# A change to a kernel

A Trainium2 kernel in Tile. Each change is traced through the code before it is run; then its result is given, and at the end why.

## The inputs

From the reference program:

~~~python
kernel_name = 'mk_conv_preact_d4_conv_nhwc128_a823c6'
~~~

The reference program's inputs, by name, type and shape:

~~~text
x: float32 [4, 56, 56, 128]
L0_conv_wq: float32 [128, 128]
L0_conv_bq: float32 [128]
L0_conv_wk: float32 [128, 128]
L0_conv_bk: float32 [128]
L0_conv_wv: float32 [128, 128]
L0_conv_bv: float32 [128]
L0_conv_wo: float32 [128, 128]
L0_conv_bo: float32 [128]
L0_conv_w1: float32 [128, 512]
L0_conv_b1: float32 [512]
L0_conv_w2: float32 [512, 128]
L0_conv_b2: float32 [128]
L0_conv_g1: float32 [128]
L0_conv_be1: float32 [128]
L0_conv_g2: float32 [128]
L0_conv_be2: float32 [128]
L1_conv_w_in: float32 [128, 512]
L1_conv_conv_w: float32 [3, 3, 1, 256]
L1_conv_conv_b: float32 [256]
L1_conv_w_xproj: float32 [256, 40]
L1_conv_w_dt: float32 [8, 256]
L1_conv_b_dt: float32 [256]
L1_conv_A_log: float32 [256, 16]
L1_conv_D_param: float32 [256]
L1_conv_ln_w: float32 [256]
L1_conv_ln_b: float32 [256]
L1_conv_w_out: float32 [256, 128]
L2_conv_kernel: float32 [3, 3, 128, 128]
L2_conv_bias: float32 [128]
L2_conv_offset_w: float32 [3, 3, 128, 18]
L2_conv_offset_b: float32 [18]
L3_conv_wq: float32 [128, 128]
L3_conv_bq: float32 [128]
L3_conv_wk: float32 [128, 128]
L3_conv_bk: float32 [128]
L3_conv_wv: float32 [128, 128]
L3_conv_bv: float32 [128]
L3_conv_wo: float32 [128, 128]
L3_conv_bo: float32 [128]
L3_conv_w1: float32 [128, 512]
L3_conv_b1: float32 [512]
L3_conv_w2: float32 [512, 128]
L3_conv_b2: float32 [128]
L3_conv_g1: float32 [128]
L3_conv_be1: float32 [128]
L3_conv_g2: float32 [128]
L3_conv_be2: float32 [128]
~~~

## The kernel

This version passes the check below. Parts that the changes do not touch are left out, as marked.

~~~python
import math
from contextlib import ExitStack
import numpy as np
import concourse.bass as bass
import concourse.tile as tile
from concourse import mybir
from concourse._compat import with_exitstack
F32 = mybir.dt.float32
F32R = mybir.dt.float32r
I32 = mybir.dt.int32
AF = mybir.ActivationFunctionType
ALU = mybir.AluOpType
AX = mybir.AxisListType
PSUM = bass.MemoryType.PSUM
DRAM = bass.MemoryType.DRAM
P = 128
HW = 56
L = HW * HW
CH = 448
NCK = L // CH
NH = 4
DK = P // NH
SCALE = 1.0 / math.sqrt(DK)
WS = 7
SHIFT = 3
NWIN = HW // WS
# ... lines 27 to 31 left out
QB = 112
NTB = L // QB
LP = NKB * KB
MW = 512
KW = L // MW * MW
NST = 16
SC = 224
TB = 28
# ... lines 40 to 44 left out
NX = DTR + 2 * NST
KK = 9
TR = HW + 2
def _swin_cols():
    return [("wq", 128), ("wk", 128), ("wv", 128), ("wo", 128),
            ("w1", 512), ("w2", 512), ("b1", 4), ("bq", 1), ("bk", 1),
            ("bv", 1), ("bo", 1), ("b2", 1), ("g1", 1), ("be1", 1), ("g2", 1), ("be2", 1)]
COLS = {
    "C": [("ident", 128), ("gmat", 128), ("center1", 128), ("center2", 128), ("others2", 128), ("ones1", 1), ("ones2", 1), ("lo", 1), ("dmask", TB), ("halves", HW), ("base", 2 * KK * NTB)],
    "L0": _swin_cols(),
    "L1": [("w_in", 512), ("w_xproj", 2 * NX), ("w_out", 256), ("conv_w", 18), ("conv_b", 2), ("b_dt", 2),
           ("A_log", 2 * NST), ("D", 2), ("ln_w", 2), ("ln_b", 2), ("w_dt", 256)],
    "L2": [("kernel", KK * 128), ("offset_w", KK * 18), ("bias", 1), ("offset_b", 1)],
    "L3": _swin_cols(),
}
def _offsets(cols):
    at, n = {}, 0
    for name, w in cols:
        at[name] = (n, w)
        n += w
    return at, n
class _Net:
    def __init__(self, ctx, tc, x, packs, out):
        self.tc, self.nc, self.x_in, self.out = tc, tc.nc, x, out
        self.B = x.shape[0]
        nc = self.nc
        wp = ctx.enter_context(tc.tile_pool(name="weights", bufs=1))
        self.keep = wp
        self.w = {}
        for i, (layer, cols) in enumerate(COLS.items()):
            at, n = _offsets(cols)
            t = wp.tile([P, n], F32, tag=f"w_{layer}", name=f"w_{layer}")
            (nc.sync if i % 2 == 0 else nc.scalar).dma_start(t, packs[layer])
            self.w[layer] = {name: t[:, o : o + k] for name, (o, k) in at.items()}
        c = self.w["C"]
        self.ident, self.gmat = c["ident"], c["gmat"]
        self.ones = {1: c["ones1"], 2: c["ones2"]}
        self.center = {1: (c["center1"],), 2: (c["center2"], c["others2"])}
        self.sel = wp.tile([P, KB], F32R, tag="sel", name="sel")
        nc.vector.memset(self.sel.bitcast(F32), 0.0)
        for h in range(NH):
            nc.vector.memset(self.sel[h * DK : h * DK + 2, :].bitcast(F32), 1.0)
        self.ident2 = wp.tile([64 + NX, NX], F32R, tag="ident2", name="ident2")
        nc.vector.memset(self.ident2.bitcast(F32), 0.0)
        for k in (0, 64):
            nc.vector.tensor_copy(self.ident2[k : k + NX, :], self.ident[:NX, :NX])
        self.one32 = wp.tile([P, DK], F32, tag="one32", name="one32")
        nc.vector.memset(self.one32, 1.0)
# ... lines 93 to 104 stand in the diff
        nc.tensor.matmul(pm[:, 0:1], lhsT=self.gmat, rhs=mv[:, 0:1], start=True, stop=True)
        mean = sb.tile([P, 1], F32, tag="gn_mean", name="gn_mean")
        nc.vector.tensor_copy(mean, pm[:, 0:1])
        dv = sb.tile([P, 1], F32, tag="gn_dv", name="gn_dv")
        nc.vector.tensor_sub(dv, mv[:, 0:1], mean)
        nc.vector.scalar_tensor_tensor(dv, dv, dv, mv[:, 1:2], ALU.mult, ALU.add)
        pv = ps.tile([P, 512], F32, tag="mm", name="gn_pv")
        nc.tensor.matmul(pv[:, 0:1], lhsT=self.gmat, rhs=dv, start=True, stop=True)
        rstd = sb.tile([P, 1], F32, tag="gn_rstd", name="gn_rstd")
        nc.scalar.activation(rstd, pv[:, 0:1], AF.Sqrt, bias=self.eps)
        nc.vector.reciprocal(rstd, rstd)
        return mean, rstd
    def gn_apply(self, out, x, gn):
        self.nc.vector.tensor_scalar(out, x, gn[0], gn[1], ALU.subtract, ALU.mult)
    def ln_center(self, xs, bank):
        n, wd = len(xs), xs[0].shape[-1]
        pcs = []
        for j in range(n):
            pcs.append(bank("ln_pc"))
            for i in range(n):
                self.nc.tensor.matmul(pcs[j][:, :wd], lhsT=self.center[n][i != j], rhs=xs[i], start=(i == 0), stop=(i == n - 1))
        return pcs
    def ln_spread(self, sq, bank, sb):
        nc, n, k = self.nc, sq.shape[1], sq.shape[2] // QB
        pv = bank("ln_pv")
        for i in range(k):
            for j in range(n):
                nc.tensor.matmul(pv[:QB, i : i + 1], lhsT=sq[:, j, i * QB : (i + 1) * QB], rhs=self.ones[n][:, 0:1], start=(j == 0), stop=(j == n - 1))
        rs = sb.tile([QB, k], F32, tag="ln_rs", name="ln_rs")
        nc.scalar.activation(rs, pv[:QB, :k], AF.Sqrt, bias=self.eps[:QB])
        nc.vector.reciprocal(rs, rs)
        return rs
    def ln_rows(self, dst, rs, bank):
        nc, k = self.nc, rs.shape[1]
        pb = bank("ln_pb")
# ... lines 140 to 156 stand in the diff
        with self.tc.tile_pool(name=f"prep_{layer}", bufs=1, space=PSUM) as ps:
            p = ps.tile([P, 512], F32, tag="mm", name="prep")
            nc.tensor.matmul(p[:, 0:1], lhsT=w["wo"], rhs=w["bv"], start=True, stop=True)
            nc.vector.tensor_add(boe, p[:, 0:1], w["bo"])
        w["boe"] = boe
    def window_pieces(self, wi):
        r0 = wi * WS + SHIFT
        cut = min(WS, HW - r0)
        rows = [(0, cut, r0)] + ([(cut, WS, 0)] if cut < WS else [])
        cc = HW - ((NWIN - 1) * WS + SHIFT)
        cols = [(0, NWIN - 1, 0, WS, SHIFT), (NWIN - 1, NWIN, 0, cc, HW - cc), (NWIN - 1, NWIN, cc, WS, 0)]
        for ra, rb, y in rows:
            for wa, wb, ca, cb, xx in cols:
                yield (slice(wa, wb), slice(ra, rb), slice(ca, cb)), (y, y + rb - ra, xx, (wb - wa) * (cb - ca), cb - ca)
# ... lines 171 to 173 left out
    def windows(self, layer, x, x1, gn, sb, bank):
        nc, w = self.nc, self.w[layer]
        img = x.rearrange("p (h w) -> p h w", w=HW)
        img1 = x1.rearrange("p (h w) -> p h w", w=HW)
        n1, ng = WS * WS, NPR * NH
        order = [(wi + 3) % NWIN for wi in range(NWIN)]
        tile_of = lambda name, shape: [sb.tile([P] + shape, F32, tag=f"{name}{i}", name=f"{name}{i}", bufs=1) for i in range(2)]
        xw, qp = tile_of("xw", [NWIN, 64]), tile_of("qp", [NPR, 3, 64])
        kb, pz = tile_of("kb", [NWIN, NH, n1]), tile_of("pz", [ng, 2, 64])
        later = {}
        def keep(name, t, shape):
            later[name, t] = sb.tile([P] + shape, F32, tag=name, name=name)
            return later[name, t]
        def tokens(t):
# ... lines 188 to 190 left out
            for (a, r, c), at in self.window_pieces(order[t]):
                (nc.vector if t < 2 else nc.gpsimd).tensor_scalar(xv[:, a, r, c], self.piece(img, at), gn[0], gn[1], ALU.subtract, ALU.mult)
            if t < 2:
                for z in (qp, kb, pz):
# ... lines 195 to 199 left out
        def queries(t):
            pq = later.pop(("q", t))[:, :BAND].rearrange("p (r j k) -> p r j k", j=2, k=n1)
            for j in range(2):
                nc.scalar.activation(qp[t % 2][:, :, 2 * j, :n1], pq[:, :, j, :], AF.Identity, bias=w["bq"])
        def keys(t):
            pk = later.pop(("k", t))[:, :BAND].rearrange("p (w k) -> p w k", k=n1)
            for h in range(NH):
                rows = slice(h * DK, (h + 1) * DK)
                nc.scalar.activation(kb[t % 2][rows, :, h, :], pk[rows], AF.Identity, bias=w["bk"][rows])
# ... lines 209 to 238 left out
        def turn(t):
            for r in range(NPR):
                pt = later["pt", t, r] = bank("pt")
                for h in range(NH):
                    nc.tensor.transpose(pt[:, h * P : (h + 1) * P], pz[t % 2][:, r * NH + h].rearrange("q j k -> q (j k)"), self.ident)
        def turned(t):
            at = keep("at", t, [NPR, NH * P])
            for r in range(NPR):
                nc.scalar.copy(at[:, r], later.pop(("pt", t, r)))
        def weigh(t):
            at, v = later.pop(("at", t)), later.pop(("v", t))
            po = bank("pwo")
            for r in range(NPR):
                for h in range(NH):
                    rows = slice(h * DK, (h + 1) * DK)
                    nc.tensor.matmul(po[rows, r * P : (r + 1) * P], lhsT=v[:, r * P + h * DK : r * P + (h + 1) * DK], rhs=at[:, r, h * P : (h + 1) * P], start=True, stop=True)
            nc.vector.tensor_copy(keep("o", t, [NWIN, n1]), po.rearrange("p (w k) -> p w k", k=64)[:, :, :n1])
        def out(t):
            py = bank("pwy")
            nc.tensor.matmul(py[:, :BAND], lhsT=w["wo"], rhs=later.pop(("o", t)).rearrange("p w k -> p (w k)"), start=True, stop=True)
            pyw = py[:, :BAND].rearrange("p (w r c) -> p w r c", r=WS, c=WS)
            for (a, r, c), at in self.window_pieces(order[t]):
                nc.scalar.activation(self.piece(img1, at), pyw[:, a, r, c], AF.Identity, bias=w["boe"])
        return dict(tokens=tokens, project=project, queries=queries, keys=keys, values=values, scores=scores,
                    exponentials=exponentials, normalize=normalize, turn=turn, turned=turned, weigh=weigh, out=out)
    def attention(self, layer, x, x1, oT, sb):
        nc, tc, w = self.nc, self.tc, self.w[layer]
        ks = sb.tile([P, LP], F32, tag="ks", name="ks")
        qs = sb.tile([P, LP], F32, tag="qs", name="qs")
        nm = sb.tile([P, L], F32R, tag="nm", name="nm")
        va = sb.tile([P, NKB, P], F32, tag="va", name="va")
        kl = sb.tile([P, NH, L - KW], F32, tag="kl", name="kl")
        nc.gpsimd.memset(ks[:, L:], 0.0)
        nc.gpsimd.memset(qs[:, L:], 0.0)
        def part(c):
            return slice(c * CH, (c + 1) * CH)
        def head(h):
            return slice(h * DK, (h + 1) * DK)
        blocks = [slice(q, min(L, q + P)) for q in range(0, L, P)]
        early = 4
        xn = oT
        with tc.manual_schedule():
            def maxima_of(i, tb):
                return tb.tile([P, NH, NCK], F32, tag="mx", name="mx", bufs=6)
            def maximum(i, h, kc, mx, bank, keys):
                q = blocks[i]
                n, m = q.stop - q.start, keys.stop - keys.start
                pm = bank("pm")
                nc.tensor.matmul(pm[:, :m], lhsT=qs[head(h), q.start : q.start + P], rhs=ks[head(h), keys], start=True, stop=True)
                nc.vector.tensor_reduce(mx[:n, h, kc : kc + 1], pm[:n, :m], AX.X, ALU.max)
            def maxima_out(i, mx, bank, tb):
                q = blocks[i]
                n = q.stop - q.start
                ng = tb.tile([P, NH], F32, tag="ng", name="ng")
                nc.vector.tensor_reduce(ng[:n], mx[:n], AX.X, ALU.max, negate=True)
                yield
                n4 = tb.tile([P, NH, DK], F32, tag="n4", name="n4")
                nc.scalar.copy(n4[:n], ng[:n, :, None].to_broadcast([n, NH, DK]))
                yield
                pt = bank("pmt")
                nc.tensor.transpose(pt[:, :n], n4[:n].rearrange("q h d -> q (h d)"), self.ident[:n, :n])
                hi = tb.tile([P, P], F32R, tag="hi", name="hi")
                nc.scalar.copy(hi[:, :n], pt[:, :n])
                nc.vector.scalar_tensor_tensor(nm[:, q], hi[:, :n].bitcast(F32), self.w["C"]["lo"], pt[:, :n], ALU.mult, ALU.add)
# ... lines 303 to 309 stand in the diff
                    (pc,) = self.ln_center([x1[:, part((c + 3) % NCK)]], bank)
                    sq = tb.tile([P, 2, CH], F32, tag="ln_sq", name="ln_sq")
                    nc.scalar.activation(sq[:, 0, :], pc[:, :CH], AF.Square)
                    ln[c] = pc, sq
                def spread(c):
                    ln[c] += (self.ln_spread(ln[c][1][:, 0:1, :], bank, tb),)
                def scale(c):
                    pc, sq, rs = ln[c]
                    self.ln_rows(sq[:, 1, :], rs, bank)
                    nc.vector.tensor_mul(sq[:, 0, :], pc[:, :CH], sq[:, 1, :])
                def shift(c):
                    nc.scalar.activation(xn[:, part(c)], ln.pop(c)[1][:, 0, :], AF.Identity, bias=w["be1"], scale=w["g1"])
                def inputs(c):
                    for n, dst in (("k", ks), ("q", qs)):
                        pq = bank("ap" + n)
                        nc.tensor.matmul(pq[:, :CH], lhsT=w["w" + n], rhs=xn[:, part(c)], start=True, stop=True)
                        nc.scalar.activation(dst[:, part(c)], pq[:, :CH], AF.Identity, bias=w["b" + n])
                    pv = bank("apv")
                    new = [k for k in range(NKB) if part(c).start < min(L, (k + 1) * KB) <= part(c).stop]
                    for i, k in enumerate(new):
                        nk = min(KB, L - k * KB)
                        nc.tensor.matmul(pv[:nk, i * P : (i + 1) * P], lhsT=xn[:, k * KB : k * KB + nk], rhs=w["wv"], start=True, stop=True)
                    n = len([k for k in new if (k + 1) * KB <= L])
                    nc.scalar.copy(va[:, new[0] : new[0] + n, :].rearrange("k b c -> k (b c)"), pv[:, : n * P])
                    if n < len(new):
                        nc.scalar.copy(va[: L - new[-1] * KB, new[-1], :], pv[: L - new[-1] * KB, n * P : (n + 1) * P])
                    there = lambda i: min(L, blocks[i].stop) <= part(c).stop
                    groups.extend((i, kc) for i in range(early) for kc in range(c + 1) if there(i) and (kc == c or blocks[i].stop > part(c).start))
                mx0 = [maxima_of(i, tb) for i in range(early)]
                groups = []
                def some():
                    if groups:
                        i, kc = groups.pop(0)
                        for h in range(NH):
                            maximum(i, h, kc, mx0[i], bank, part(kc))
                def do(name, t):
                    if name in of_windows:
                        if 0 <= t < NWIN:
                            of_windows[name](t)
                    elif 0 <= t < NCK:
                        {"center": center, "spread": spread, "scale": scale, "shift": shift, "inputs": inputs}[name](t)
                for name in ("tokens", "project", "queries", "keys", "values"):
                    do(name, 0)
                do("tokens", 1)
                for u in range(NWIN + 1):
                    if u != 1:
                        do("scores", u)
                    do("out", u - 1)
                    some()
                    do("tokens", u + 2)
                    if u != 1:
                        do("exponentials", u)
                    do("center", u - 2)
                    if u != 1:
                        do("normalize", u)
                    do("project", u + 1)
                    do("spread", u - 2)
                    do("queries", u + 1)
                    do("values", u + 1)
# ... lines 369 to 390 left out
            with tc.tile_pool(name="at_sb", bufs=2) as tb, tc.tile_pool(name="at_ps", bufs=2, space=PSUM) as ps:
                bank = lambda name: ps.tile([P, 512], F32, tag="mm", name=name, bufs=7)
                todo = [[(i, kc) for i in range(early, len(blocks)) for kc in range(L // MW)] for h in range(NH)]
                total_m = sum(map(len, todo))
                mxs, left, outs, late, steps, lasts = {}, {}, [], [], [], []
# ... lines 396 to 413 left out
                def last_keys():
                    while lasts:
# ... lines 416 to 418 left out
                        pm = bank("pl")
# ... lines 420 to 460 left out
                def values(g):
# ... lines 462 to 464 left out
                    if k == 0:
                        m["po"] = ps.tile([P, 512], F32, tag="po", name="po", bufs=1)
                    src = lambda h: es[g, h // 2][:, h % 2, :]
                    for h in range(NH):
                        nc.tensor.matmul(m["po"][head(h), :CH], lhsT=va[:nk, k, head(h)], rhs=src(h)[:nk], start=(k == 0), stop=(k == NKB - 1))
                    if k in by_ones(qc):
                        pd = bank("pd")
                        ones(nk, src, pd)
                        if k == by_ones(qc)[0]:
                            m["rest"] = tb.tile([P, CH], F32, tag="rest", name="rest")
# ... lines 475 to 477 left out
                    for p in range(2):
                        es.pop((g - 1, p), None)
                    if k == NKB - 1:
                        m["ou"] = tb.tile([P, CH], F32, tag="ou", name="ou", bufs=1)
                        nc.scalar.copy(m["ou"], m["po"][:, :CH])
# ... lines 483 to 486 left out
                def invert(qc, i):
                    r = made[qc]["rest"][:, i * QB : (i + 1) * QB]
                    nc.vector.reciprocal(r, r)
                def normalize(qc):
                    m = made.pop(qc)
                    nc.gpsimd.tensor_mul(oT[:, part(qc)], m["ou"], m["rest"])
                ng = NCK * NKB
                for g in range(ng + 8):
                    qc, k = divmod(g, NKB)
                    if g < ng and k == 0 and qc >= 1:
                        while outs:
# ... lines 498 to 514 left out
                        values(g - 1)
                    if qc >= 1 and k == 4:
                        total(qc - 1)
                    if qc >= 1 and k == 7:
                        normalize(qc - 1)
                assert not made and not outs and not any(todo)
    def swin(self, layer, x, last=None):
        nc, tc, w = self.nc, self.tc, self.w[layer]
        with tc.tile_pool(name="sw1", bufs=1) as s1:
            x1 = s1.tile([P, L], F32, tag="x1", name="x1")
# ... lines 525 to 554 stand in the diff
        nc.scalar.activation(self.A, w["A_log"], AF.Exp)
        nc.vector.tensor_scalar_mul(self.A, self.A, -1.0)
        self.D4 = self.keep.tile([P, 2], F32, tag="D4", name="D4")
        nc.vector.tensor_scalar_mul(self.D4, w["D"], 4.0)
        self.xd_d = [self.dpool.tile([NX, L], F32, tag=f"xd{b}", name=f"xd_d{b}") for b in range(self.B)]
        self.dl_d = [self.dpool.tile([P, 2, L], F32, tag=f"dl{b}", name=f"dl_d{b}") for b in range(self.B)]
    def mamba(self, b, x):
        nc, tc, w = self.nc, self.tc, self.w["L1"]
        with tc.tile_pool(name="mb", bufs=1) as s1:
            xa = s1.tile([P, 2, L], F32, tag="xa", name="xa")
            gn = self.mamba_conv(b, x, xa, s1)
            ya = s1.tile([P, 2, L], F32, tag="big", name="ya")
            for j in range(2):
                nc.vector.tensor_scalar_mul(ya[:, j, :], xa[:, j, :], self.D4[:, j : j + 1])
            self.mamba_scan(b, xa, ya, s1)
            self.mamba_out(x, ya, gn)
    def mamba_conv(self, b, x, xa, s1):
        nc, tc, w = self.nc, self.tc, self.w["L1"]
        xp = s1.tile([P, 2, TR, TR], F32, tag="big", name="xp")
        nc.gpsimd.memset(xp, 0.0)
        with tc.tile_pool(name="mc", bufs=2) as sb, tc.tile_pool(name="mc_ps", bufs=2, space=PSUM) as ps:
# ... lines 576 to 582 stand in the diff
                for j in range(2):
                    pi = ps.tile([P, 512], F32, tag="mm", name="pi")
                    nc.tensor.matmul(pi[:, :CH], lhsT=w["w_in"][:, j * P : (j + 1) * P], rhs=xg, start=True, stop=True)
                    dst = xp[:, j, 1 + 8 * c : 9 + 8 * c, 1 : 1 + HW]
                    src = pi[:, :CH].rearrange("p (h w) -> p h w", w=HW)
                    if j == 0:
                        nc.scalar.copy(dst, src)
                    else:
                        nc.vector.tensor_copy(dst, src)
            def steps(c):
                cols = slice(c * CH, (c + 1) * CH)
                px = ps.tile([P, 512], F32, tag="xd", name="px", bufs=1)
                for j in range(2):
                    nc.tensor.matmul(px[:NX, :CH], lhsT=w["w_xproj"][:, j * NX : (j + 1) * NX], rhs=xa[:, j, cols], start=(j == 0), stop=(j == 1))
                xd = sb.tile([NX, CH], F32, tag="xd", name="xd")
                nc.scalar.copy(xd, px[:NX, :CH])
                nc.sync.dma_start(self.xd_d[b][:, cols], xd)
                pd = ps.tile([P, 2, 512], F32, tag="dt", name="pd", bufs=1)
                for j in range(2):
                    nc.tensor.matmul(pd[:, j, :CH], lhsT=w["w_dt"][:DTR, j * P : (j + 1) * P], rhs=xd[:DTR, :], start=True, stop=True)
                nc.sync.dma_start(self.dl_d[b][:, :, cols], self.softplus(pd[:, :, :CH], w["b_dt"], sb))
            for c in range(NCK):
                for j in range(2):
                    pc = ps.tile([P, 512], F32, tag="cv", name="pc")
                    for k in range(KK):
                        ky, kx = k // 3, k % 3
                        nc.tensor.matmul(
                            pc[:, :CH].rearrange("p (h w) -> p h w", w=HW),
# ... lines 611 to 615 left out
                    nc.scalar.activation(xa[:, j, c * CH : (c + 1) * CH], pc[:, :CH], AF.Silu, bias=w["conv_b"][:, j : j + 1])
                steps(c)
        return gn
# ... lines 619 to 625 left out
    def mamba_scan(self, b, xa, ya, s1):
# ... lines 627 to 629 left out
        with tc.tile_pool(name="ms", bufs=2) as sb, tc.tile_pool(name="ms_ps", bufs=2, space=PSUM) as ps, tc.manual_schedule():
            carry = sb.tile([P, 2, 4, NST, 2], F32, tag="carry", name="carry", bufs=1)
            nc.vector.memset(carry, 0.0)
            x2 = sb.tile([64 + NX, SC], F32R, tag="x2", name="x2", bufs=1)
            nc.gpsimd.memset(x2.bitcast(F32), 0.0)
# ... lines 635 to 637 left out
            def bank(name):
                return ps.tile([P, 512], F32, tag="mm", name=name)
            def chunk(c):
# ... lines 641 to 649 left out
                def high():
                    m["xs"] = sb.tile([NX, SC // TB, 4, TB], F32, tag="xs", name="xs", bufs=1)
# ... lines 652 to 656 left out
                    nc.gpsimd.tensor_tensor(m["xs"][:, :, 1, :], split(m["xd"]), split(m["xh"].bitcast(F32)), ALU.subtract)
# ... lines 658 to 783 left out
            def add_up(u):
# ... lines 785 to 793 left out
                if e == 1:
                    pairs.pop(q)
            def sum_out(q):
                backs[q] = sb.tile([YR, 2, P], F32, tag="ys", name="ys", bufs=6)
                nc.scalar.copy(backs[q].rearrange("r e c -> r (e c)"), sums.pop(q)[:YR, : 2 * P])
            def back(g):
                pb = made[g]["pb"] = bank("pyb")
                for r in range(2):
                    for d in range(4):
                        t = backs[4 * g + 2 * r + d // 2]
                        nc.tensor.matmul(pb[:, (2 * d + r) * HW : (2 * d + r + 1) * HW], lhsT=t[:, d % 2, :], rhs=halves, start=True, stop=True)
            def back_add(g, d):
                pb = made[g]["pb"][:, 2 * d * HW : (2 * d + 2) * HW].rearrange("p (r t) -> p r t", t=HW)
                yv = self.direction(ya[:, g % 2, :], d, 2 * (g // 2), 2)
                nc.vector.tensor_tensor(yv, yv, pb, ALU.add)
# ... lines 809 to 817 left out
            for u in range(-32, nu + 9):
# ... lines 819 to 822 left out
                for f in soon.pop(u, ()):
# ... lines 824 to 836 left out
                for f in plan.pop(u, ()):
                    f()
            assert not plan and not soon
    def softplus(self, pd, b, sb):
        nc, n = self.nc, pd.shape[-1]
        dl = sb.tile([P, 2, n], F32, tag="dl", name="dl")
        e = sb.tile([P, 2, n], F32, tag="sp_e", name="sp_e")
        u = sb.tile([P, 2, n], F32, tag="sp_u", name="sp_u")
        for j in range(2):
            nc.vector.tensor_scalar(dl[:, j, :], pd[:, j, :], b[:, j : j + 1], None, ALU.add)
        nc.vector.scalar_tensor_tensor(e, dl, -1.0, dl, ALU.mult, ALU.max)
        nc.scalar.activation(e, e, AF.Exp, scale=-1.0)
        nc.vector.tensor_scalar_add(u, e, 1.0)
        nc.vector.scalar_tensor_tensor(e, u, -1.0, e, ALU.add, ALU.subtract)
        nc.scalar.activation(u, u, AF.Ln)
        nc.vector.tensor_sub(u, u, e)
        nc.vector.scalar_tensor_tensor(dl, dl, 0.0, u, ALU.max, ALU.add)
# ... lines 854 to 878 stand in the diff
        z = self.keep.tile([116, 4 * P], F32, tag="z", name="zero")
        nc.vector.memset(z, 0.0)
        for t in self.tables:
            nc.sync.dma_start(
                t.rearrange("(a b) c -> a b c", a=116), z[:, None, :].to_broadcast([116, TR * TR // 116, 4 * P])
            )
    def deform(self, b, x):
        nc, tc, w = self.nc, self.tc, self.w["L2"]
        tab = self.tables[b]
        n2 = NTB * KK
        with tc.tile_pool(name="df", bufs=1) as s1:
            idx = s1.tile([QB, n2], I32, tag="idx", name="idx")
            wt = s1.tile([QB, n2, 4], F32, tag="wt", name="wt")
# ... lines 892 to 898 stand in the diff
                gt = sb.tile([QB, NTB, P], F32, tag="gt", name="gt")
                for t in range(0, NTB, 4):
                    pt = ps.tile([P, 512], F32, tag="mm", name="pgt")
                    for i in range(4):
                        nc.tensor.transpose(pt[:QB, i * P : (i + 1) * P], xg[:, (t + i) * QB : (t + i + 1) * QB], self.ident)
                    nc.scalar.copy(gt[:, t : t + 4, :].rearrange("q t c -> q (t c)"), pt[:QB, :])
                tv = tab.rearrange("(t r x) (k c) -> r x t k c", r=2, x=TR, k=4)
                for k in range(4):
                    for r in range(2):
                        y = r + 1 - k // 2
                        dst = tv[y % 2, 1 - k % 2 : 1 - k % 2 + HW, y // 2 : y // 2 + NTB, k, :]
                        (nc.sync, nc.scalar)[r].dma_start(dst, gt[r * HW : (r + 1) * HW, :, :])
                of = sb.tile([18, L], F32, tag="of", name="of")
                for c in range(NCK):
                    pf = ps.tile([P, 512], F32, tag="mm", name="pf")
# ... lines 914 to 922 left out
                    nc.scalar.activation(of[:, c * CH : (c + 1) * CH], pf[:18, :CH], AF.Identity, bias=w["offset_b"][:18, :])
                pt = ps.tile([P, 512], F32, tag="mm", name="pof")
                for t in range(NTB):
                    nc.tensor.transpose(pt[:QB, t * 18 : (t + 1) * 18], of[:, t * QB : (t + 1) * QB], self.ident[:18, :18])
                pos = sb.tile([QB, 2 * n2], F32, tag="pos", name="pos")
                nc.vector.tensor_add(pos, pt[:QB, : 2 * n2], self.w["C"]["base"][:QB, :])
                nc.vector.tensor_scalar(pos, pos, -1.0, float(HW), ALU.max, ALU.min)
                fi = sb.tile([QB, 2 * n2], I32, tag="fi", name="fi")
                nc.vector.tensor_copy(fi, pos)
                fl = sb.tile([QB, 2 * n2], F32, tag="fl", name="fl")
                nc.vector.tensor_copy(fl, fi)
                up = sb.tile([QB, 2 * n2], F32, tag="up", name="up")
                nc.vector.tensor_tensor(up, fl, pos, ALU.is_gt)
                nc.vector.tensor_sub(fl, fl, up)
                fr = sb.tile([QB, 2, 2 * n2], F32, tag="fr", name="fr")
                nc.vector.tensor_sub(fr[:, 1, :], pos, fl)
                nc.vector.tensor_scalar(fr[:, 0, :], fr[:, 1, :], -1.0, 1.0, ALU.mult, ALU.add)
                fl2 = fl.rearrange("q (n s) -> q n s", s=2)
                ix = sb.tile([QB, n2], F32, tag="ix", name="ix")
                nc.vector.scalar_tensor_tensor(ix, fl2[:, :, 0], float(TR), fl2[:, :, 1], ALU.mult, ALU.add)
# ... lines 943 to 947 left out
            with tc.tile_pool(name="dg", bufs=2) as sb, tc.tile_pool(name="dg_ps", bufs=2, space=PSUM) as ps:
                for c in range(NCK):
                    vt = sb.tile([P, KK, CH], F32, tag="vt", name="vt")
                    for i in range(CH // QB):
                        t = c * (CH // QB) + i
                        g = sb.tile([QB, KK, 4, P], F32, tag="g", name="g", bufs=4)
# ... lines 954 to 962 left out
                        nc.vector.tensor_tensor(gf, gf, wv[:, :, None].to_broadcast([QB, KK * 4, P]), ALU.mult)
                        nc.vector.tensor_add(g[:, :, 0:2, :], g[:, :, 0:2, :], g[:, :, 2:4, :])
                        val = sb.tile([QB, KK, P], F32, tag="val", name="val")
                        nc.vector.tensor_add(val, g[:, :, 0, :], g[:, :, 1, :])
                        for k in range(0, KK, 3):
                            pt = ps.tile([P, 3, QB], F32, tag="tr", name="pvt", bufs=3)
                            for m in range(3):
                                nc.tensor.transpose(pt[:, m, :], val[:, k + m, :], self.ident[:QB, :QB])
                            nc.scalar.copy(vt[:, k : k + 3, i * QB : (i + 1) * QB], pt)
                    po = ps.tile([P, 512], F32, tag="y", name="pdo")
                    for k in range(KK):
# ... lines 974 to 979 stand in the diff
            self.nc.sync.dma_start(x[:, cols], self.x_in[b + 1][:, cols])
    def run(self):
        x = self.x
        self.nc.sync.dma_start(x, self.x_in[0])
        self.swin_prepare("L0")
        self.swin_prepare("L3")
# ... lines 986 to 991 stand in the diff
            self.swin("L3", x, last=b)
@with_exitstack
def kernel_body(ctx: ExitStack, tc: tile.TileContext, x, packs, out):
    _Net(ctx, tc, x, packs, out).run()
def _constants():
    ident = np.eye(P, dtype=np.float32)
    gmat = np.kron(np.eye(32), np.full((4, 4), 0.25)).astype(np.float32)
    q = np.arange(P)
    lo = -(q % 2).astype(np.float32)[:, None]
# ... lines 1001 to 1009 left out
    return {"ident": ident, "gmat": gmat, "ones1": np.full((P, 1), 1.0 / P, np.float32),
            "ones2": np.full((P, 1), 0.5 / P, np.float32), "center1": (ident - 1.0 / P).astype(np.float32),
            "center2": (ident - 0.5 / P).astype(np.float32), "others2": np.full((P, P), -0.5 / P, np.float32), "lo": lo, "dmask": dmask, "halves": halves, "base": base.reshape(P, -1)}
def _swin_pack(g):
    by_part = lambda a: np.ascontiguousarray(a.reshape(-1, P).T)
    d = {n: g(n) for n in ("wq", "wk", "wv", "wo", "w1")}
    d["w2"] = g("w2").reshape(4, P, P).transpose(1, 0, 2).reshape(P, -1)
    for n in ("b1", "bq", "bk", "bv", "bo", "b2", "g1", "be1", "g2", "be2"):
        d[n] = by_part(g(n))
    return d
def _mamba_pack(g):
    halves = lambda a: a.reshape((2, P) + a.shape[1:]).swapaxes(0, 1).reshape(P, -1)
    d = {"w_in": g("w_in"), "w_xproj": halves(g("w_xproj")), "w_out": halves(g("w_out")), "A_log": halves(g("A_log"))}
    d["conv_w"] = halves(np.ascontiguousarray(g("conv_w").reshape(KK, 2 * P).T))
    for n in ("conv_b", "b_dt", "ln_w", "ln_b"):
# ... lines 1025 to 1028 left out
def _deform_pack(g):
    return {"kernel": g("kernel").reshape(KK, P, P).transpose(1, 0, 2).reshape(P, -1),
            "offset_w": g("offset_w").reshape(KK, P, 18).transpose(1, 0, 2).reshape(P, -1),
            "bias": g("bias").reshape(P, 1), "offset_b": g("offset_b").reshape(18, 1)}
def _packs(inputs):
    def getter(layer):
        return lambda n: np.ascontiguousarray(inputs[f"{layer}_conv_{n}"])
# ... lines 1036 to 1038 left out
    for layer, cols in COLS.items():
        at, n = _offsets(cols)
        a = np.zeros((P, n), np.float32)
        for name, (o, w) in at.items():
            v = parts[layer][name]
            assert v.shape[1] == w, (layer, name, v.shape)
            a[: v.shape[0], o : o + w] = v
        out[layer] = a
    return out
def kernel(**inputs):
# ... lines 1049 to 1051 left out
    B = x.shape[0]
# ... lines 1053 to 1063 left out
~~~

## The check

Each version is built for the chip and then run in the instruction-level simulator with its race detector on. The run must end, and the outputs must be finite and agree with the reference within bounds. A version can fail by a data race, a semaphore race, a deadlock, NaN or inf, wrong values, a read of memory that it has not written, or a refusal by the build. The simulator fills memory that was never written with NaN and refuses most reads of bytes that still belong to an earlier tile. Tile gives a tile its slot at its first write; tiles of one tag take their slots in the order in which the code first writes them, while other ready work may be reordered; a deadlock over slots is found when the kernel is built.

## Change 1, to the kernel above

~~~diff
--- before.py
+++ after.py
@@ -93,12 +93,13 @@
         self.eps = wp.tile([P, 1], F32, tag="eps", name="eps")
         nc.vector.memset(self.eps, 1e-5)
         self.x = wp.tile([P, L], F32, tag="x", name="x")
+        self.st = wp.tile([P, NCK, 6], F32, tag="gn_st", name="gn_st")
         self.dpool = ctx.enter_context(tc.tile_pool(name="tables", bufs=1, space=DRAM))
-    def group_norm(self, x, sb, ps):
+    def stats(self, x, c):
+        self.nc.vector.bn_stats(self.st[:, c, :], x[:, c * CH : (c + 1) * CH])
+    def group_norm(self, sb, ps):
         nc = self.nc
-        st = sb.tile([P, NCK, 6], F32, tag="gn_st", name="gn_st")
-        for c in range(NCK):
-            nc.vector.bn_stats(st[:, c, :], x[:, c * CH : (c + 1) * CH])
+        st = self.st
         mv = sb.tile([P, 2], F32, tag="gn_mv", name="gn_mv")
         nc.vector.bn_aggr(mv, st.rearrange("p c s -> p (c s)"))
         pm = ps.tile([P, 512], F32, tag="mm", name="gn_pm")
@@ -140,17 +141,6 @@
         for i in range(k):
             nc.tensor.matmul(pb[:, i * QB : (i + 1) * QB], lhsT=rs[:, i : i + 1].to_broadcast([QB, P]), rhs=self.ident[:QB, :QB], start=True, stop=True)
         nc.scalar.copy(dst, pb[:, : k * QB])
-    def layer_norm(self, outs, xs, gb, sb, bank):
-        nc, n, wd = self.nc, len(xs), xs[0].shape[-1]
-        pcs = self.ln_center(xs, bank)
-        sq = sb.tile([P, n, wd], F32, tag="ln_sq", name="ln_sq")
-        for j in range(n):
-            nc.scalar.activation(sq[:, j, :], pcs[j][:, :wd], AF.Square)
-        rb = sb.tile([P, wd], F32, tag="ln_rb", name="ln_rb")
-        self.ln_rows(rb, self.ln_spread(sq, bank, sb), bank)
-        for j in range(n):
-            nc.vector.tensor_mul(sq[:, j, :], pcs[j][:, :wd], rb)
-            nc.scalar.activation(outs[j], sq[:, j, :], AF.Identity, bias=gb[1][:, j : j + 1], scale=gb[0][:, j : j + 1])
     def swin_prepare(self, layer):
         nc, w = self.nc, self.w[layer]
         boe = self.keep.tile([P, 1], F32, tag=f"boe_{layer}", name=f"boe_{layer}")
@@ -303,7 +293,7 @@
                 yield
             with tc.tile_pool(name="ap_sb", bufs=2) as tb, tc.tile_pool(name="ap_ps", bufs=8, space=PSUM) as ps:
                 bank = lambda name: ps.tile([P, 512], F32, tag="mm", name=name)
-                of_windows = self.windows(layer, x, x1, self.group_norm(x, tb, ps), tb, bank)
+                of_windows = self.windows(layer, x, x1, self.group_norm(tb, ps), tb, bank)
                 nc.gpsimd.memset(kl, 0.0)
                 ln = {}
                 def center(c):
@@ -525,30 +515,68 @@
             oT = s1.tile([P, L], F32, tag="oT", name="oTi")
             with tc.tile_pool(name="sw2", bufs=1) as s2:
                 self.attention(layer, x, x1, oT, s2)
-            with tc.tile_pool(name="mlp", bufs=2) as sb, tc.tile_pool(name="mlp_ps", bufs=6, space=PSUM) as ps:
-                x2 = x1
-                xn = sb.tile([P, L], F32, tag="xn2", name="xn2", bufs=1)
-                for c in range(NCK):
-                    cols = slice(c * CH, (c + 1) * CH)
-                    turned = (c - 3) % NCK
-                    py = ps.tile([P, 512], F32, tag="mm", name="py2")
-                    nc.tensor.matmul(py[:, :CH], lhsT=w["wo"], rhs=oT[:, turned * CH : (turned + 1) * CH], start=True, stop=True)
-                    nc.vector.scalar_tensor_tensor(x2[:, cols], py[:, :CH], w["boe"], x1[:, cols], ALU.add, ALU.add)
-                    self.layer_norm([xn[:, cols]], [x2[:, cols]], (w["g2"], w["be2"]), sb, lambda name: ps.tile([P, 512], F32, tag="mm", name=name))
-                    nc.gpsimd.tensor_add(x2[:, cols], x2[:, cols], x[:, cols])
-                for c in range(NCK):
-                    cols = slice(c * CH, (c + 1) * CH)
-                    h = sb.tile([P, 4, CH], F32, tag="h", name="h")
-                    for f in range(4):
-                        ph = ps.tile([P, 512], F32, tag="mm", name="ph")
-                        nc.tensor.matmul(ph[:, :CH], lhsT=w["w1"][:, f * P : (f + 1) * P], rhs=xn[:, cols], start=True, stop=True)
-                        nc.scalar.activation(h[:, f, :], ph[:, :CH], AF.Gelu, bias=w["b1"][:, f : f + 1])
-                    py = ps.tile([P, 512], F32, tag="y", name="py3", bufs=2)
-                    for f in range(4):
-                        nc.tensor.matmul(py[:, :CH], lhsT=w["w2"][:, f * P : (f + 1) * P], rhs=h[:, f, :], start=(f == 0), stop=(f == 3))
-                    nc.vector.scalar_tensor_tensor(x[:, cols], py[:, :CH], w["b2"], x2[:, cols], ALU.add, ALU.add)
-                    if last is not None:
-                        self.finish(last, x, cols)
+            self.mlp(layer, x, x1, oT, last)
+    def mlp(self, layer, x, x1, oT, last):
+        nc, tc, w = self.nc, self.tc, self.w[layer]
+        with tc.tile_pool(name="mlp", bufs=2) as sb, tc.tile_pool(name="mlp_ps", bufs=8, space=PSUM) as ps, tc.manual_schedule():
+            bank = lambda name: ps.tile([P, 512], F32, tag="mm", name=name)
+            x2, m = x1, {}
+            def cols(n):
+                c = (n + 3) % NCK
+                return slice(c * CH, (c + 1) * CH)
+            def residual(n):
+                py = bank("py2")
+                nc.tensor.matmul(py[:, :CH], lhsT=w["wo"], rhs=oT[:, n * CH : (n + 1) * CH], start=True, stop=True)
+                nc.vector.scalar_tensor_tensor(x2[:, cols(n)], py[:, :CH], w["boe"], x1[:, cols(n)], ALU.add, ALU.add)
+            def center(n):
+                (m["pc", n],) = self.ln_center([x2[:, cols(n)]], bank)
+                m["sq", n] = sb.tile([P, 2, CH], F32, tag="ln_sq", name="ln_sq")
+                nc.scalar.activation(m["sq", n][:, 0, :], m["pc", n][:, :CH], AF.Square)
+                nc.gpsimd.tensor_add(x2[:, cols(n)], x2[:, cols(n)], x[:, cols(n)])
+            def spread(n):
+                m["rs", n] = self.ln_spread(m["sq", n][:, 0:1, :], bank, sb)
+            def scale(n):
+                sq = m["sq", n]
+                self.ln_rows(sq[:, 1, :], m.pop(("rs", n)), bank)
+                nc.vector.tensor_mul(sq[:, 0, :], m.pop(("pc", n))[:, :CH], sq[:, 1, :])
+            def shift(n):
+                m["xn", n] = sb.tile([P, CH], F32, tag="xn2", name="xn2")
+                nc.scalar.activation(m["xn", n], m.pop(("sq", n))[:, 0, :], AF.Identity, bias=w["be2"], scale=w["g2"])
+            def hidden(n, fs):
+                for f in fs:
+                    if f == 0:
+                        m["h", n] = sb.tile([P, 4, CH], F32, tag="h", name="h")
+                    ph = bank("ph")
+                    nc.tensor.matmul(ph[:, :CH], lhsT=w["w1"][:, f * P : (f + 1) * P], rhs=m["xn", n], start=True, stop=True)
+                    nc.scalar.activation(m["h", n][:, f, :], ph[:, :CH], AF.Gelu, bias=w["b1"][:, f : f + 1])
+            def result(n):
+                h = m.pop(("h", n))
+                py = bank("py3")
+                for f in range(4):
+                    nc.tensor.matmul(py[:, :CH], lhsT=w["w2"][:, f * P : (f + 1) * P], rhs=h[:, f, :], start=(f == 0), stop=(f == 3))
+                m["py", n] = py
+            def store(n):
+                nc.vector.scalar_tensor_tensor(x[:, cols(n)], m.pop(("py", n))[:, :CH], w["b2"], x2[:, cols(n)], ALU.add, ALU.add)
+                if last is not None:
+                    self.finish(last, x, cols(n))
+                else:
+                    self.stats(x, (n + 3) % NCK)
+            def do(f, n, *args):
+                if 0 <= n < NCK:
+                    f(n, *args)
+            residual(0)
+            for n in range(-1, NCK):
+                do(center, n + 1)
+                do(hidden, n, (0, 1))
+                if n < 0:
+                    residual(1)
+                do(spread, n + 1)
+                do(hidden, n, (2, 3))
+                do(residual, n + 2 if n >= 0 else -1)
+                do(scale, n + 1)
+                do(result, n)
+                do(shift, n + 1)
+                do(store, n)
     def mamba_prepare(self):
         nc, w = self.nc, self.w["L1"]
         self.A = self.keep.tile([P, 2 * NST], F32, tag="A", name="A")
@@ -576,7 +604,7 @@
             dg = sb.tile([P, 18, P], F32, tag="dg", name="dg", bufs=1)
             for i in range(18):
                 nc.vector.tensor_scalar_mul(dg[:, i, :], self.ident, w["conv_w"][:, i : i + 1])
-            gn = self.group_norm(x, s1, ps)
+            gn = self.group_norm(s1, ps)
             for c in range(NCK):
                 xg = sb.tile([P, CH], F32, tag="xg", name="xg")
                 self.gn_apply(xg, x[:, c * CH : (c + 1) * CH], gn)
@@ -854,25 +882,58 @@
         return dl
     def mamba_out(self, x, ya, gn):
         nc, tc, w = self.nc, self.tc, self.w["L1"]
-        with tc.tile_pool(name="mo", bufs=2) as sb, tc.tile_pool(name="mo_ps", bufs=6, space=PSUM) as ps:
-            z = sb.tile([P, 2, L], F32, tag="z", name="z", bufs=1)
+        with tc.tile_pool(name="mo", bufs=2) as sb, tc.tile_pool(name="mo_ps", bufs=8, space=PSUM) as ps, tc.manual_schedule():
+            bank = lambda name: ps.tile([P, 512], F32, tag="mm", name=name)
+            part = lambda c: slice(c * CH, (c + 1) * CH)
+            m = {}
+            def mean(c):
+                pm = bank("pm")
+                for j in range(2):
+                    nc.tensor.matmul(pm[:, :CH], lhsT=self.center[2][1], rhs=ya[:, j, part(c)], start=(j == 0), stop=(j == 1))
+                xc = m["xc", c] = sb.tile([P, 2, CH], F32, tag="xc", name="xc", bufs=3)
+                sq = m["sq", c] = sb.tile([P, 2, CH], F32, tag="sq", name="sq")
+                for j in range(2):
+                    nc.vector.tensor_add(xc[:, j, :], pm[:, :CH], ya[:, j, part(c)])
+                for j in range(2):
+                    nc.scalar.activation(sq[:, j, :], xc[:, j, :], AF.Square)
+            def gate(c):
+                xg = sb.tile([P, CH], F32, tag="xg", name="xg2")
+                self.gn_apply(xg, x[:, part(c)], gn)
+                z = m["z", c] = sb.tile([P, 2, CH], F32, tag="z", name="z", bufs=3)
+                for j in range(2):
+                    pz = bank("pz")
+                    nc.tensor.matmul(pz[:, :CH], lhsT=w["w_in"][:, (2 + j) * P : (3 + j) * P], rhs=xg, start=True, stop=True)
+                    nc.scalar.activation(z[:, j, :], pz[:, :CH], AF.Silu)
+            def spread(c):
+                m["rs", c] = self.ln_spread(m.pop(("sq", c)), bank, sb)
+            def scale(c):
+                xc, rs = m["xc", c], m.pop(("rs", c))
+                pb = bank("ln_pb")
+                for i in range(CH // QB):
+                    nc.tensor.matmul(pb[:, i * QB : (i + 1) * QB], lhsT=rs[:, i : i + 1].to_broadcast([QB, P]), rhs=self.ident[:QB, :QB], start=True, stop=True)
+                for j in range(2):
+                    nc.vector.tensor_mul(xc[:, j, :], pb[:, :CH], xc[:, j, :])
+                for j in range(2):
+                    nc.scalar.activation(xc[:, j, :], xc[:, j, :], AF.Identity, bias=w["ln_b"][:, j : j + 1], scale=w["ln_w"][:, j : j + 1])
+                nc.vector.tensor_mul(xc, xc, m.pop(("z", c)))
+            def out(c):
+                xc = m.pop(("xc", c))
+                po = bank("pmo")
+                for j in range(2):
+                    nc.tensor.matmul(po[:, :CH], lhsT=w["w_out"][:, j * P : (j + 1) * P], rhs=xc[:, j, :], start=(j == 0), stop=(j == 1))
+                nc.vector.tensor_add(x[:, part(c)], x[:, part(c)], po[:, :CH])
+                self.stats(x, c)
+            mean(0)
+            gate(0)
             for c in range(NCK):
-                cols = slice(c * CH, (c + 1) * CH)
-                xg = sb.tile([P, CH], F32, tag="xg", name="xg2")
-                self.gn_apply(xg, x[:, cols], gn)
-                for j in range(2):
-                    pz = ps.tile([P, 512], F32, tag="mm", name="pz")
-                    nc.tensor.matmul(pz[:, :CH], lhsT=w["w_in"][:, (2 + j) * P : (3 + j) * P], rhs=xg, start=True, stop=True)
-                    nc.scalar.activation(z[:, j, cols], pz[:, :CH], AF.Silu)
-            for c in range(NCK):
-                cols = slice(c * CH, (c + 1) * CH)
-                yn = sb.tile([P, 2, CH], F32, tag="yn", name="yn")
-                self.layer_norm([yn[:, j, :] for j in range(2)], [ya[:, j, cols] for j in range(2)], (w["ln_w"], w["ln_b"]), sb, lambda name: ps.tile([P, 512], F32, tag="mm", name=name))
-                nc.vector.tensor_mul(yn, yn, z[:, :, cols])
-                po = ps.tile([P, 512], F32, tag="y", name="pmo", bufs=2)
-                for j in range(2):
-                    nc.tensor.matmul(po[:, :CH], lhsT=w["w_out"][:, j * P : (j + 1) * P], rhs=yn[:, j, :], start=(j == 0), stop=(j == 1))
-                nc.vector.tensor_add(x[:, cols], x[:, cols], po[:, :CH])
+                spread(c)
+                if c + 1 < NCK:
+                    mean(c + 1)
+                    gate(c + 1)
+                if c >= 1:
+                    out(c - 1)
+                scale(c)
+            out(NCK - 1)
     def deform_prepare(self):
         nc, tc = self.nc, self.tc
         self.tables = [self.dpool.tile([TR * TR, 4 * P], F32, tag=f"tab{b}", name=f"tab{b}") for b in range(self.B)]
@@ -892,7 +953,7 @@
             with tc.tile_pool(name="dc", bufs=1) as sb, tc.tile_pool(name="dc_ps", bufs=2, space=PSUM) as ps:
                 gp = sb.tile([P, TR, TR], F32, tag="gp", name="gp")
                 nc.gpsimd.memset(gp, 0.0)
-                gn = self.group_norm(x, sb, ps)
+                gn = self.group_norm(sb, ps)
                 self.gn_apply(gp[:, 1 : 1 + HW, 1 : 1 + HW], x.rearrange("p (h w) -> p h w", w=HW), gn)
                 xg = sb.tile([P, L], F32, tag="xg", name="xgd")
                 self.gn_apply(xg, x, gn)
@@ -974,6 +1035,7 @@
                         nc.tensor.matmul(po[:, :CH], lhsT=w["kernel"][:, k * P : (k + 1) * P], rhs=vt[:, k, :], start=(k == 0), stop=(k == KK - 1))
                     cols = slice(c * CH, (c + 1) * CH)
                     nc.vector.scalar_tensor_tensor(x[:, cols], po[:, :CH], w["bias"], x[:, cols], ALU.add, ALU.add)
+                    self.stats(x, c)
     def finish(self, b, x, cols):
         self.nc.sync.dma_start(self.out[b][:, cols], x[:, cols])
         if b + 1 < self.B:
@@ -986,6 +1048,8 @@
         self.mamba_prepare()
         self.deform_prepare()
         for b in range(self.B):
+            for c in range(NCK):
+                self.stats(x, c)
             self.swin("L0", x)
             self.mamba(b, x)
             self.deform(b, x)
~~~

### Trace

1. Hunks in order.
- `__init__`: adds `self.st` [P, 7, 6] F32 to the bufs=1 `weights` pool. `stats(x, c)` writes `self.st[:, c, :]`, and `group_norm` loses its own `bn_stats` loop.
- `layer_norm` is removed. The attention, mamba and deform calls of `group_norm` drop `x`.
- `swin`: the MLP moves to `mlp`, under `manual_schedule`, with one PSUM tag `mm` of 8 banks and the SBUF tags `ln_sq`, `xn2`, `h`, `ln_rs`.
- `mamba_out`: manual order, `mm` of 8 banks, `xc` and `z` bufs=3, `sq` and `xg` bufs=2.
- `deform` and `run`: added `stats` calls.

2. Who writes `self.st` before each `bn_aggr`? CH = 448 and L = 3136, so NCK = 7. In `run`, `for c in range(NCK): self.stats(x, c)` precedes `swin("L0")`, so all seven rows exist. L0 has `last=None`, so `store(n)` takes the else branch, `self.stats(x, (n + 3) % NCK)`. For n = 0..6 that gives chunks 3, 4, 5, 6, 0, 1, 2, each once and each after the write of `x[:, cols(n)]` with the same index. Mamba therefore reads statistics of the L0 result. `out(c)` refreshes all seven for deform, and deform's added line does so for L3. L3 has `last=b`: no stats, but `finish` reloads x and the next b starts with the full loop. Every consumer sees the current x.

3. Could an `st` row be overwritten before its reader? `bn_aggr` of each layer stands in the code before that layer's first `stats`. Tile tracks write-after-read on the same tile, and both run on VectorE. `gn` itself lives in `gn_mean` and `gn_rstd`, not in `st`, so the late use in `gate` is untouched by new statistics.

4. Does `gate` read x before `out` changes it? In iteration c, `gate(c + 1)` reads chunk c+1, while `out(c - 1)` writes chunk c-1. At c = 0 there is no `out`. At c = 6 there is no `gate`, `out(5)` runs, and after the loop `out(6)`. Disjoint chunks, and each chunk is read first.

5. MLP loop by hand. `residual(0)`, then n = -1: `center(0)`, hidden skipped, `residual(1)`, `spread(0)`, `do(residual, -1)` is a no-op, `scale(0)`, result skipped, `shift(0)`, store skipped. n = 0: `center(1)` needs residual 1, present; `hidden(0)` needs `m["xn", 0]`, present; then `residual(2)`. n = 3: `center(4)`, with residual 4 made at n = 2. n = 5: `residual(7)` is skipped and `center(6)` has residual 6 from n = 4. n = 6: only hidden, result, store. No missing dictionary key.

6. Can the 8 `mm` banks deadlock under fixed order? The longest-held tile is `ln_pc`, from `center(n + 1)` to the `tensor_mul` in `scale(n + 1)`. Between them come ph, ph, ln_pv, ph, ph, py2, ln_pb: seven allocations. With pc that is exactly eight. `ln_pb` takes the slot of the tile just before pc, `py3(n-1)`, whose last reader is `store(n-1)`, earlier in the order. The next tile, `py3(n)`, comes in the code after `nc.vector.tensor_mul(sq[:, 0, :], m.pop(("pc", n))...`. Had `result` stood before `scale`, the order would have been circular; it does not. `py3(n)` is read in `store(n)` before the next `center`. At exactly eight it fits.

7. SBUF slots in the MLP. `sq(n+1)` reuses `sq(n-1)`, finished in `shift(n-1)`. `xn2(n+1)` is first written in `shift(n+1)` and reuses `xn(n-1)`, last read by `hidden(n-1)`. `h(n)` reuses `h(n-2)`, consumed in `result(n-2)`. `ln_rs` is read in the same iteration it is written. All releases precede the new write in code order.

8. MLP values. The old turned index was (c-3)%7 for chunk c; `cols(n)` inverts it: `oT` chunk n pairs with c = (n+3)%7. `center` reads `x2` through the matmul before `nc.gpsimd.tensor_add(x2..., x...)` writes it, as the old order had. That GpSimd add is SBUF only, legal. It uses x before `store(n)` overwrites the same columns, and `residual(n)` touches only its own columns. `finish` runs after `store` for those columns, when nothing later reads the old x there.

9. PSUM groups. `py3` accumulates f = 0..3 alone in its bank, with `start=(f == 0)`. `ln_spread` puts four column groups in one bank, but each group finishes before the next start; by the Trainium skill's PSUM page the flag clears has_written bits and not data, so finished columns stay.

10. Mamba arithmetic. `self.center[2][1]` is `others2`, filled with -0.5/P; summed over both halves it gives -mean, so `xc = ya - mean`, the same as `center2` and `others2` gave. Spread uses `ones[2]` = 0.5/P over both halves. `tensor_mul(xc, pb, xc)` and the adds each take one PSUM input, within the one-PSUM-input limit of the skill's PSUM page. Then affine, gate product, `w_out`: as before.

11. Mamba slots. At `mean(c + 1)`, chunks c-1, c and c+1 of `xc` are live, three, matching bufs=3; c-2 was read by `out(c-2)` one iteration earlier. `sq(c+1)` needs `sq(c-1)`, read by `spread(c-1)`. `z` has at most two live. PSUM tiles are each consumed inside the function that makes them: no holding.

12. Space. PSUM: 8 x 2 KiB = 16 KiB exactly, with only that pool open, since the earlier PSUM pools close first. MLP SBUF: 7168 + 3584 + 14336 plus small, less than before because the full `xn2` (12544) is gone. `mo` also shrinks, as `z` was 25088. The permanent growth is 168 bytes plus padding; the mamba pool lost the same tile. The attention total cannot be formed from printed lines.

13. Leftovers. No printed line still calls `layer_norm` or the old `group_norm` signature. `bn_stats` takes 448 elements, the same width as before. In `deform`, `stats` follows the write of the same columns on VectorE, with the tile dependency providing the wait.

14. Weighing. No fault was found. The riskiest new access is `py3(n)`, closed by `scale` standing before `result`. What remains open is the 168-byte growth in unseen attention space. The forecast is a pass.

Verdict before the run: it passes the check (chance of passing: 89 in 100).

### Result

The version passed the check. It also gave the right result on a Trainium2 chip.

## Why change 1 passed

A near version deadlocked:

~~~text
DeadlockException: Deadlock detected!
Tile xc_22229 (needed by I-22231, InstTensorTensor from kernel.py::896) is waiting for a slot of tag 'xc' (without tag= or offset=, a tile's tag is its name) of pool 'mo' (bufs=2); all of that tag's slots are held by xc_22159, xc_22189.
If the tiles on a line above must be live at the same time, raise bufs= for their tag or give some of them another tag.
  line 1123, in kernel: with tile.TileContext(nc) as tc:
~~~

From that version to this one:

~~~diff
--- before.py
+++ after.py
@@ -891,5 +891,5 @@
                 for j in range(2):
                     nc.tensor.matmul(pm[:, :CH], lhsT=self.center[2][1], rhs=ya[:, j, part(c)], start=(j == 0), stop=(j == 1))
-                xc = m["xc", c] = sb.tile([P, 2, CH], F32, tag="xc", name="xc")
+                xc = m["xc", c] = sb.tile([P, 2, CH], F32, tag="xc", name="xc", bufs=3)
                 sq = m["sq", c] = sb.tile([P, 2, CH], F32, tag="sq", name="sq")
                 for j in range(2):
~~~

The tightest place is the tag `xc` in `mamba_out`. Each trip of the loop runs `spread(c)`, `mean(c + 1)`, `gate(c + 1)`, `out(c - 1)`, `scale(c)`. At c = 1, `mean(2)` writes a third `xc` tile while two are still needed: chunk 0 until the `w_out` matmuls of `out(0)`, which stand later in the same trip, and chunk 1 until `out(1)` in the next. Under `tc.manual_schedule()` each engine keeps the kernel's order, so the `w_out` matmuls of `out(0)` stay behind the matmuls of `gate(2)` on TensorE, and those need the `xg` that `gn_apply` writes on VectorE behind that write. The line `sb.tile([P, 2, CH], F32, tag="xc", name="xc", bufs=3)` gives the third slot. At c = 2 chunk 0 has been released, so three always suffice.

The near version differs only in lacking that `bufs=3`, so the pool's `bufs=2` applied. Its message says xc_22229, needed by I-22231 (InstTensorTensor, the form of the `tensor_add` in `mean`), waits while xc_22159 and xc_22189 hold all slots; likely these are chunks 2, 0 and 1.

The rule, from the message and this order: a tag needs as many slots as it has tiles live at a first write, where the reads that would free one wait behind that write. `sq` needs one, since `spread(c)` reads chunk c before `mean(c + 1)` writes the next, and has two; `z` needs two and has three.

The trace in hindsight. Step 11 decided it: c-1, c and c+1 of `xc` are live at `mean(c + 1)`, "three, matching bufs=3". The near version's deadlock confirms that two are too few.

Step 6 is false in "Had `result` stood before `scale`, the order would have been circular" and in "At exactly eight it fits". Its seven allocations after `pc` are counted rightly, but they are not eight live tiles: each `ph` is released by its Gelu, `ln_pv` by its Sqrt, `py2` by `residual`, before `ln_pb`. With slots taken from those free, `pc` and an early `py3` would hold two banks of eight (not run). Step 14 repeats this as the riskiest access; that was `xc`.

The pass settles step 14's doubt about the 168-byte growth in attention space, whose total rests on left-out lines.

To carry over. When a loop is software-pipelined under a manual order, count for each tag the tiles still awaiting a later reader at each first write, and compare that number with its `bufs`, the pool's default included.
